# A change to a kernel

A Trainium2 kernel in raw Bass. Each change is traced through the code before it is run; then its result is given, and at the end why.

## The inputs

From the reference program:

~~~python
kernel_name = 'mk_gnn_resnorm_d1_gnn_r8_bcbf58'
_drawn_inputs = setup_inputs
def setup_inputs(seed: int=0):
    np.random.seed(seed)
    _w = jnp.asarray
    def _rec_inputs():
        import jax
        import jax.numpy as jnp
        _gk = jax.random.key(seed)
        x = -0.000202 + 1 * jax.random.normal(jax.random.fold_in(_gk, 1), (6250, 128), jnp.float32)
        src = jax.random.randint(jax.random.fold_in(_gk, 2), (200000,), 0, 6250, jnp.int32)
        dst = jnp.minimum((6250 * jax.random.uniform(jax.random.fold_in(_gk, 3), (200000,)) ** 2.0).astype(jnp.int32), 49999)
        _o = jnp.argsort(dst, stable=True)
        src = src[_o]
        dst = dst[_o]
        edge_attr_128 = -5.16925e-05 + 1.00005 * jax.random.normal(jax.random.fold_in(_gk, 11), (200000, 128), jnp.float32)
        return (x, src, dst, edge_attr_128)
    x, src, dst, edge_attr_128 = _rec_inputs()
    def _L0_gnn_setup():
        import jax, jax.numpy as jnp
        import numpy as np
        N = 6250
        E = 100000
        D = 128
        DE = 128
        L = 3
        key = jax.random.key(seed)
        ks = jax.random.split(key, 10)
        s = 0.05
        return dict(x=jax.random.normal(ks[0], (N, D), jnp.float32), edge_index=jax.random.randint(ks[1], (2, E), 0, N, jnp.int32), edge_attr=jax.random.normal(ks[2], (E, DE), jnp.float32), W=jax.random.normal(ks[3], (L, D, D), jnp.float32) * s, att_src=jax.random.normal(ks[4], (L, D), jnp.float32) * s, att_dst=jax.random.normal(ks[5], (L, D), jnp.float32) * s, W_e=jax.random.normal(ks[6], (L, DE, D), jnp.float32) * s, att_edge=jax.random.normal(ks[7], (L, D), jnp.float32) * s, bias=jnp.zeros((L, D), jnp.float32), ln_gamma=jnp.ones((L, D), jnp.float32), ln_beta=jnp.zeros((L, D), jnp.float32))
    _L0_gnn_all = _L0_gnn_setup()
    _L0_gnn_in = {k: v for k, v in _L0_gnn_all.items() if k in ('W', 'att_src', 'att_dst', 'W_e', 'att_edge', 'bias', 'ln_gamma', 'ln_beta')}
    del _L0_gnn_all
    return {'x': x, 'src': src, 'dst': dst, 'edge_attr_128': edge_attr_128, 'L0_gnn_W': _L0_gnn_in['W'], 'L0_gnn_att_src': _L0_gnn_in['att_src'], 'L0_gnn_att_dst': _L0_gnn_in['att_dst'], 'L0_gnn_W_e': _L0_gnn_in['W_e'], 'L0_gnn_att_edge': _L0_gnn_in['att_edge'], 'L0_gnn_bias': _L0_gnn_in['bias'], 'L0_gnn_ln_gamma': _L0_gnn_in['ln_gamma'], 'L0_gnn_ln_beta': _L0_gnn_in['ln_beta']}
def setup_inputs(seed=0):
    import zlib
    import numpy as np
    out = dict(_drawn_inputs(seed))
    spreads = {'L0_gnn_bias': (0.0, 0.1), 'L0_gnn_ln_gamma': (1.0, 0.2), 'L0_gnn_ln_beta': (0.0, 0.1)}
    factors = {'edge_attr_128': 3.713,
     'L0_gnn_att_dst': 51.869,
     'L0_gnn_W_e': 3.459,
     'L0_gnn_att_edge': 3.673}
    for name, (base, spread) in spreads.items():
        noise = np.random.default_rng([zlib.crc32(name.encode()), seed]).standard_normal(out[name].shape)
        drawn = base * np.exp(spread * noise) if base else spread * noise
        out[name] = jnp.asarray(drawn.astype(out[name].dtype))
    for name, factor in factors.items():
        out[name] = (out[name] * factor).astype(out[name].dtype)
    return out
~~~

## The kernel

This version passes the check below. Parts that the changes do not touch are left out, as marked.

~~~python
import numpy as np
import concourse.bass as bass
from concourse import mybir
from contextlib import ExitStack
FP32 = mybir.dt.float32
INT32 = mybir.dt.int32
BF16 = mybir.dt.bfloat16
ALU = mybir.AluOpType
ACT = mybir.ActivationFunctionType
AX = mybir.AxisListType
P = 128
N, E, D, L = 6250, 200000, 128, 3
# ... lines 13 to 71 left out
def build(nc, x, ei, chunk_last, edge_attr, w, wt, wet, att, params, out):
# ... lines 73 to 90 left out
    with ctx:
        sb, ps_, sem = tensors(ctx)
        banks = [ps_(f"bank{i}") for i in range(8)]
        ident = sb("ident", [P, P])
        identb = sb("identb", [P, P], BF16)
# ... lines 96 to 109 left out
        with ExitStack() as st:
# ... lines 111 to 220 left out
            t_stored = [sem("l_t_stored0"), sem("l_t_stored1")]
# ... lines 222 to 241 left out
            def bc_group(a, c):
                return a[:, bass.ds(c * CT, CT)].unsqueeze(2).broadcast_to([P, CT, D])
            def bc_param(l, c):
                return par[:, bass.ds(l, 1), c, :].broadcast_to([P, CT, D])
# ... lines 246 to 267 left out
            with nc.Block() as block:
# ... lines 269 to 474 left out
                        for k in range(slots):
                            if k % HG == 0:
                                pool.wait_ge(s["slots_free"], 2 * g + 1 + k // HG)
                                pool.sem_inc(s["pool_paused"], 1)
                            p.indirect_dma_start(ring[:, h * G + k, 0:ROW], None, table,
                                                 bass.IndirectOffsetOnAxis(ixs[:, h, k:k + 1], 0))\
                                .then_inc(tail_gathered if last and k >= HG else gathered[h], 16)
                    def layer_start(l):
                        pool.wait_ge(s["table_stored"], 16 * NQ * (l + 1))
                        pool.sem_inc(s["pool_paused"], 1)
                    p.iota(iota_row[:, :], [[1, P]], base=0, channel_multiplier=0,
                           allow_small_or_imprecise_dtypes=True).then_inc(z["consts_made"], 1)
                    p.iota(iota_col[:, :], [[1, 1]], base=0, channel_multiplier=1,
                           allow_small_or_imprecise_dtypes=True).then_inc(z["consts_made"], 1)
                    p.iota(vid[:, :], [[P, NBK]], base=0, channel_multiplier=1,
                           allow_small_or_imprecise_dtypes=True).then_inc(z["consts_made"], 1)
                    p.iota(vid2[:, :], [[G, NSB]], base=0, channel_multiplier=1,
                           allow_small_or_imprecise_dtypes=True).then_inc(z["consts_made"], 1)
                    p.iota(sel[:, :, 0:NSB], [[P, NBK], [-G, NSB]], base=0, channel_multiplier=1,
                           allow_small_or_imprecise_dtypes=True).then_inc(z["consts_made"], 1)
                    p.iota(sel[:, :, NSB:NU], [[P, NBK], [0, 1]], base=-VT, channel_multiplier=1,
                           allow_small_or_imprecise_dtypes=True).then_inc(z["consts_made"], 1)
                    p.memset(ones_row[:, :], 1.0).then_inc(z["consts_made"], 1)
                    p.memset(ones[:, :], 1.0).then_inc(z["consts_made"], 1)
                    p.memset(basis[:, :], -ALPHA).then_inc(z["consts_made"], 1)
                    p.memset(zeros[:, :], 0.0).then_inc(z["consts_made"], 1)
                    p.memset(ident[:, :], 0.0).then_inc(z["consts_made"], 1)
                    pool.wait_ge(z["consts_made"], 11)
                    p.affine_select(out=ident[:, :], in_=ident[:, :], compare_op=ALU.not_equal, fill=1.0,
                                    base=0, pattern=[[-1, P]], channel_multiplier=1).then_inc(z["consts_made"], 1)
                    p.affine_select(out=basis[:, :], in_=basis[:, :], compare_op=ALU.not_equal, fill=1.0 - ALPHA,
                                    base=0, pattern=[[-1, P]], channel_multiplier=1).then_inc(z["consts_made"], 1)
                    pool.wait_ge(z["consts_made"], 13)
                    p.affine_select(out=basis[:, :], in_=basis[:, :], compare_op=ALU.not_equal, fill=D ** -0.5,
                                    base=1 - P, pattern=[[0, P]], channel_multiplier=1).then_inc(z["consts_made"], 1)
                    pool.wait_ge(z["consts_made"], 14)
                    p.affine_select(out=basis[:, :], in_=basis[:, :], compare_op=ALU.not_equal, fill=0.0,
                                    base=1 - P, pattern=[[1, P]], channel_multiplier=0).then_inc(z["consts_made"], 1)
                    pool.wait_ge(z["chunks_known"], 1)
                    for i, (b0, b1) in enumerate(PASSES):
                        for b in range(b0, b1):
                            p.indirect_dma_start(eit[:, b, :], None, ei, bass.IndirectOffsetOnAxis(cvb[:, b:b + 1], 0))\
                                .then_inc(ints_gathered[i], 16)
                    layer_start(0)
                    for h in range(2):
                        superblock(0, 0, h)
                        for b in range(2):
                            pool.wait_ge(t_stored[b], 16 * ((h + 1) * (EPS_ // 2) + (EXTRA + 2 - b) // 2))
                        p.indirect_dma_start(traw[:, h, :], None, tnat, bass.IndirectOffsetOnAxis(cvi[:, h:h + 1], 0))\
                            .then_inc(t_first[h], 16)
                    with pool.Fori(1, NP2 - 1) as pr:
                        for h in range(2):
                            superblock(0, pr, h)
                    for h in range(2):
                        superblock(0, NP2 - 1, h, h == 1)
                    with pool.Fori(1, L) as l:
                        layer_start(l)
                        with pool.Fori(0, NP2 - 1) as pr:
                            for h in range(2):
                                superblock(l, pr, h)
                        for h in range(2):
                            superblock(l, NP2 - 1, h, h == 1)
                    pool.wait_ge(s["x_again"], 16)
                    pool.sem_inc(s["pool_paused"], 1)
                    with pool.Fori(0, NCK) as c:
                        p.tensor_tensor(group(xagain, c), group(xagain, c), bc_param(L - 1, 2), ALU.add)\
                            .then_inc(s["x_beta"], 1)
                    for j, (t0, n) in enumerate(QUADS):
                        pool.wait_ge(s["x_turned_kept"], L * NQ + j + 1)
                        if j >= 2:
                            pool.wait_ge(s["sums_made"], j - 1)
                        pool.sem_inc(s["pool_paused"], 1)
                        turned = xt[:, j % 2, 0:n * P].rearrange("p (t c) -> p t c", c=P)
                        p.tensor_tensor(xsq[j % 2][:, 0:n, :], turned, turned, ALU.mult).then_inc(s["turned_squared"], 1)
                @block.tensor
                def _(pe):
                    t = nc.tensor
                    words = [pe.alloc_register(f"word{k}") for k in range(NWORD)]
                    def pause():
                        pe.sem_inc(s["pe_paused"], 1)
                    def t_product(c, par, p=P):
                        pe.wait_ge(s["ea_kept"], c + 1)
                        pe.wait_ge(s["t_kept"], c)
                        for k in range(SUB):
                            last = t.matmul(banks[5][0:p, k * L:(k + 1) * L], eat[:, par, k * p:(k + 1) * p],
                                            vcol[:, :], start=True, stop=True)
                        last.then_inc(s["t_made"], 1)
                    def turn_group(c, jpar, gi, p=P, p_before=P):
                        if not isinstance(c, int) or c >= 2:
                            pe.wait_ge(s["ea_kept"], c - 1)
                        for k in range(SUB):
                            last = t.transpose(banks[6 + gi][:, k * p:(k + 1) * p],
                                               ea[0:p, jpar, gi * SUB + k, :], ident[0:p, 0:p])
                        last.then_inc(s["ea_turned"], 1)
                        if not isinstance(c, int) or c >= 1:
                            t_product(c - 1, 1 - gi, p_before)
                    def turn_item(j, jpar, loads):
                        pe.wait_ge(ea_loaded[jpar], 16 * loads)
                        rest, after_rest = (isinstance(j, int) and j == k for k in range(2))
                        for gi in range(NGRP):
                            turn_group(2 * j + gi, jpar, gi, RP if rest else P,
                                       RP if rest or (after_rest and gi == 0) else P)
                    def transform(l):
                        def product(j):
                            pe.wait_ge(s["x_turned_kept"], l * NQ + j + 1)
                            if isinstance(l, int) and j == 0:
                                pe.wait_ge(z["wx_made"], 1)
                            if isinstance(l, int) and j == 2:
                                pe.wait_ge(z["chunks_known"], 1)
                            if j >= 3:
                                pe.wait_ge(s["h_kept"], l * NQ + j - 2)
                            pause()
                            for k in range(QUADS[j][1]):
                                last = t.matmul(product_of(j, k), xt[:, j % 2, k * P:(k + 1) * P], wx[:, bass.ds(l, 1), :],
                                                start=True, stop=True)
                            last.then_inc(s["h_made"], 1)
                        for j, (t0, n) in enumerate(QUADS):
                            if isinstance(l, int):
                                for i, (first, _) in enumerate(X_PARTS):
                                    if first == t0:
                                        pe.wait_ge(x_loaded[i], 16)
                            else:
                                pe.wait_ge(s["u_made"], (l - 1) * NT + t0 + n)
                            if j >= 2:
                                pe.wait_ge(s["x_turned_kept"], l * NQ + j - 1)
                            pause()
                            for k in range(n):
                                last = t.transpose(banks[j % 2][:, k * P:(k + 1) * P], nodes[:, t0 + k, 0:D], ident[:, :])
                            last.then_inc(s["x_turned"], 1)
                            if j:
                                product(j - 1)
                        product(NQ - 1)
                        pe.wait_ge(s["h_kept"], (l + 1) * NQ)
                        pause()
                    def pick(B, bi, taken=None):
                        b0, n = BATCH[bi]
                        tiles = [pe.snap(tile_of(pe, words, b0 + k)) for k in range(n)]
                        pe.wait_ge(s["hot_t_made"], B + 2)
                        if bi == 0:
                            pe.wait_ge(s["d_taken"], taken + 1)
                        for k in range(n):
                            last = t.matmul(banks[2][:, (b0 + k) * 3:(b0 + k) * 3 + 3], hot_t[:, bi % 2, k * P:(k + 1) * P],
                                            dsplit[:, bass.ds(tiles[k], 1), :], start=True, stop=True)
                        last.then_inc(s["d_picked"], 1)
                    def chain(gu, h, n, edges=None):
                        back = brow if n == G else tbrow
                        pe.wait_ge(s["logits_cols"], gu + 1)
                        if edges is not None:
                            pe.wait_ge(s["ea_kept"], edges)
                        pause()
                        t.transpose(banks[6][0:n, 0:P], scol[:, 0:n], ident[:, :]).then_inc(s["logits_rows"], 1)
                        pe.wait_ge(s["prefix_max"], gu + 1)
                        pause()
                        t.transpose(banks[7][0:1, 0:n], fmax[0:n, P - 1:P], ident[0:n, 0:n]).then_inc(s["tails_row"], 1)
                        pe.wait_ge(s["carry_row"], gu + 1)
                        pause()
                        t.transpose(banks[6][0:n, 0:1], crow[:, h, 0:n], ident[0:1, 0:1]).then_inc(s["carry_cols"], 1)
                        pe.wait_ge(s["suffix_max"], gu + 1)
                        pause()
                        t.transpose(banks[7][0:1, 0:n], bmax[0:n, 0:1], ident[0:n, 0:n]).then_inc(s["heads_row"], 1)
                        pe.wait_ge(s["back_row"], gu + 1)
                        pause()
                        t.transpose(banks[6][0:n, 0:1], back[:, h, 1:n + 1], ident[0:1, 0:1]).then_inc(s["back_cols"], 1)
                        pe.wait_ge(s["w_rows"], gu + 1)
                        pe.wait_ge(s["maxima_made"], gu + 1)
                        pause()
                        t.transpose(banks[7][:, 0:n], wrow[0:n, :], ident[0:n, 0:n])
                        t.transpose(banks[7][:, n:2 * n], lastmax[0:n, :], ident[0:n, 0:n])
                        for k in range(L):
                            last = t.transpose(banks[7][:, (2 + k) * n:(3 + k) * n], tirow[0:n, h, k * P:(k + 1) * P],
                                               ident[0:n, 0:n])
                        last.then_inc(s["w_cols"], 1)
                        pe.wait_ge(s["w_cols"], gu + 1)
                        pe.sem_inc(s["struct_used"], 1)
                        pe.wait_ge(s["carry_factor"], gu + 1)
                        t.matmul(banks[6][:, 0:1], ones_row[:, :], drop[:, 1:2], start=True, stop=True)\
                            .then_inc(s["factor_spread"], 1)
                        if edges is not None:
                            pe.wait_ge(s["fcol_made"], gu + 1)
                        pause()
                    def visits(l, pr, h, q, edges, picks):
                        g = l * NSB + 2 * pr + h
                        nxt = (2 * pr + h + 1) * 2 * NWORD
                        for bi, (b0, n) in enumerate(BATCH):
                            B = l * DLAYER + (2 * pr + h + 1) * DSB + q * NBT + bi
# ... lines 660 to 705 left out
                    for l in range(L):
# ... lines 707 to 709 left out
                        last = t.matmul(banks[2][:, l * DC:(l + 1) * DC], bcol[:, l:l + 1].broadcast_to([P, P]),
# ... lines 711 to 731 left out
                    for b in range(NBK):
                        last = t.matmul(banks[4][:, 0:NU], cb[:, b:b + 1].broadcast_to([P, P]), sel[:, b, :],
# ... lines 734 to 743 left out
                    for l in range(1, L):
                        last = t.matmul(banks[3][:, (l - 1) * WXW:l * WXW],
                                        gb[:, l - 1, 1:2].broadcast_to([P, P]), wx[:, l, :], start=True, stop=True)
# ... lines 747 to 798 left out
                def _(act):
# ... lines 800 to 918 left out
                    act.dma_start(tnat[0:whole, :].rearrange("(c p) f -> p c f", p=P),
                                  zeros[:, :].unsqueeze(1).broadcast_to([P, NCH // P, L * P])).then_inc(z["t_cleared"], 16)
# ... lines 921 to 968 left out
                def _(dve):
# ... lines 970 to 1007 left out
                    def keep_h(l, j):
                        t0, n = QUADS[j]
                        if isinstance(l, int):
                            dve.wait_ge(s["h_made"], j + 1)
                            for k in range(0, n, 2):
                                m = min(2, n - k)
                                pair = banks[2 + 2 * (j % 3) + k // 2][:, 0:m * WXW].rearrange("p (t c) -> p t c", c=WXW)
                                last = v.tensor_tensor(hbuf[:, t0 + k:t0 + k + m, :], pair,
                                                       shift[:, 0:1, :].broadcast_to([P, m, WXW]), ALU.add)
# ... lines 1017 to 1178 left out
                    def visits(l, pr, h, q, picks):
# ... lines 1180 to 1193 left out
                        def one_hots(bi):
                            b0, n = BATCH[bi]
                            v.tensor_tensor(hot[:, b0 % 8:b0 % 8 + n, :], banks[1][:, 0:P].unsqueeze(1).broadcast_to([P, n, P]),
                                            rdcol[:, bass.ds(first + q * HG + b0, n)].unsqueeze(2).broadcast_to([P, n, P]),
# ... lines 1198 to 1301 left out
                    v.tensor_copy(bext[:, :, 0:DC], basis[:, 0:DC].unsqueeze(1).broadcast_to([P, L, DC]))
                    v.tensor_copy(identb[:, :], ident[:, :])
# ... lines 1304 to 1323 left out
                    link(v.tensor_tensor(cmp, vid[:, :].unsqueeze(2).broadcast_to([P, NBK, NT]),
                                         nrow[:, 1:NT + 1].unsqueeze(1).broadcast_to([P, NBK, NT]), ALU.is_ge))
# ... lines 1326 to 1329 left out
                    link(v.tensor_tensor(cmp2, vid2[:, :].unsqueeze(2).broadcast_to([G, NSB, NT]),
                                         nrow[0:G, 1:NT + 1].unsqueeze(1).broadcast_to([G, NSB, NT]), ALU.is_ge))
# ... lines 1332 to 1345 left out
                    def masks(i):
# ... lines 1347 to 1353 left out
                        link(v.tensor_tensor(rel, dst, n128[:, b0:b1].unsqueeze(2).broadcast_to([P, nb, P]), ALU.subtract))
# ... lines 1355 to 1472 left out
~~~

## The check

Each version is built for the chip and then run in the instruction-level simulator with its race detector on. The run must end, and the outputs must be finite and agree with the reference within bounds. A version can fail by a data race, a semaphore race, a deadlock, NaN or inf, wrong values, a read of memory that it has not written, or a refusal by the build. The simulator fills memory that was never written with NaN and refuses most reads of bytes that still belong to an earlier tile. The race detector takes semaphore waits and drains, with what follows from them, as order. Queue order serves between TensorE's matmuls and transposes, except in the row-tile case below; on another engine it does not order a compute instruction's write after an earlier compute instruction's read, whatever the distance. It also counts as data races, when nothing orders them, two engines on one PSUM bank and 32-partition quadrant, reads included; two matmuls from different row tiles of one tiling mode into one bank and quadrant; and two Pool instructions in which different Q7 cores both read or both write the same 16 partitions, the cores being counted from each operand's start partition. A wait on an engine's compute instruction covers its earlier compute instructions. Most reads of SBUF or PSUM bytes last written under another tensor's name are refused, padding included.

## Change 1, to the kernel above

~~~diff
--- before.py
+++ after.py
@@ -559,6 +559,9 @@
                             last = t.matmul(banks[5][0:p, k * L:(k + 1) * L], eat[:, par, k * p:(k + 1) * p],
                                             vcol[:, :], start=True, stop=True)
                         last.then_inc(s["t_made"], 1)
+                    def warm():
+                        t.matmul(banks[5][:, P:4 * P], identb[:, :], identb[:, :].unsqueeze(1).broadcast_to([P, 3, P]),
+                                 start=True, stop=True)
                     def turn_group(c, jpar, gi, p=P, p_before=P):
                         if not isinstance(c, int) or c >= 2:
                             pe.wait_ge(s["ea_kept"], c - 1)
@@ -574,6 +577,7 @@
                         for gi in range(NGRP):
                             turn_group(2 * j + gi, jpar, gi, RP if rest else P,
                                        RP if rest or (after_rest and gi == 0) else P)
+                            warm()
                     def transform(l):
                         def product(j):
                             pe.wait_ge(s["x_turned_kept"], l * NQ + j + 1)
~~~

### Trace

1. Hunk one defines `warm()`, a TensorE matmul into `banks[5][:, P:4 * P]`, fp32 columns 128 to 511 on all 128 partitions. Its stationary operand is `identb`, its moving operand `identb` broadcast to [P, 3, P]. It has `start=True, stop=True`, no wait and no increment. Hunk two calls `warm()` in `turn_item` after each `turn_group`, so NGRP times per item.

2. Is the matmul legal? The moving operand has 3 * 128 = 384 columns, within 512, and the output has 384 columns. Both operands are bf16 in SBUF and the output is a PSUM bank. Columns 128 to 511 occupy bytes 512 to 2047 of the 2 KiB bank, so the write stays inside it. A 3-D moving operand against a flat output already occurs in `t.matmul(product_of(j, k), ..., wx[:, bass.ds(l, 1), :], ...)`. Nothing printed makes the build refuse it.

3. Does `warm()` damage the data of `t_product`? That function writes `banks[5][0:p, k * L:(k + 1) * L]` for k in 0..SUB-1, with L = 3. Turning fills `banks[6 + gi][:, k * p:(k + 1) * p]`, so a full bank of 512 fp32 columns gives SUB at most 4, and the t columns end at 12 or earlier. These are disjoint from 128 to 511. The Trainium skill's PSUM page says a `start` matmul clears has_written bits over the bank and quadrants, not the data. Each t matmul is complete in itself with `start=True`, so no partial sum is lost. The values survive.

4. Who else uses bank 5 while `warm()` runs? First item, j = 0, gi = 0: `turn_group(0, ...)` issues transposes, increments `ea_turned` to 1, and calls no `t_product` since c is 0. `warm()` follows. For gi = 1, `turn_group(1, ...)` issues transposes, increments `ea_turned` to 2, then `t_product(0, ...)` waits `ea_kept` >= 1 and `t_kept` >= 0, writes bank 5 and increments `t_made` to 1. The next TensorE instruction is `warm()`.

5. What may happen after `t_made` reaches 1? The t values in bank 5 must leave through ScalarE or VectorE, as GpSimd and DMA have no PSUM access. That engine increments `t_kept` when done. `t_product(1)` waits `t_kept` >= 1, which protects the bank from the next product. `warm()` stands before that wait: no `wait_ge(s["t_kept"], ...)` precedes it for the product just issued.

6. Could the reader be held until `warm()` has finished? `t_made` sits on the last t matmul, before `warm()`, and a wait on it covers earlier instructions only. The first increment that could cover this `warm()` is `ea_turned` = 3, on the transposes of group 2. A reader that first waited for that value would be ordered, but the lines of the evacuation are left out, and the handshake `t_made` / `t_kept` shown here needs no such delay.

7. A middle trip: item j, gi = 0. `turn_group(2 * j)` waits `ea_kept` >= 2j - 1, transposes, then `t_product(2j - 1)` waits `t_kept` >= 2j - 1, writes and signals `t_made` = 2j. `warm()` then writes bank 5 while the consumer of product 2j - 1 is released. The same overlap recurs at gi = 1 and at the last item.

8. Does the disjointness of step 3 help? The check counts two engines on one bank and 32-partition quadrant as a race, reads included. The skill's PSUM page says the same of the chip: disjoint columns still collide, with wrong reads. `warm()` spans all four quadrants, so even a product of RP partitions shares a quadrant with it. TensorE queue order settles only `warm()` against the t matmuls.

9. Is `identb` written in time? `v.tensor_copy(identb[:, :], ident[:, :])` on VectorE writes it under that name. Whether TensorE waits for that copy before the first item lies in left-out lines; this stays a second, open exposure.

10. Could `warm()` hang anything? It neither waits nor increments, so no semaphore count shifts.

11. Weighing: the shape, data and semaphore questions close, `identb` stays open, and the fault that the printed handshake supports is the unsequenced TensorE write to bank 5 right after `t_made`, against the evacuating read. Only an unseen extra wait in the reader would order it. The forecast is a PSUM bank conflict, reported as a data race.

Verdict before the run: it fails with a data race (chance of passing: 9 in 100).

### Result

The version failed with a data race.

~~~text
PsumBankConflict: PSUM bank conflict (core 0): Activation READ(bank5) and the earlier PE WRITE(bank5) both use PSUM bank 5, partitions 0-31, and nothing orders them: the earlier instruction is PE instruction #130 and engine Activation is only synchronized with PE instructions through #129.
Prior Instruction I-9492 :  PE Matmult out=[dt.float32@bank5_set+128:[[512, 128], [1, 384]]] in=[dt.bfloat16@identb_set:[[128, 128], [0, 3], [1, 128]], dt.bfloat16@identb_set:[[128, 128], [1, 128]]] start_tensor_calc=True stop_tensor_calc=True tile_size=(128, 128) tile_position=(0, 0) 
Current Instruction I-19265 : ACT Activation wait:S[l_t_stored0]>=0 out=[dt.float32@tcol_set:[[48, 40], [1, 4], [8, 3]]] in=[dt.float32@bank5_set:[[512, 40], [1, 12]], 0, 1, 0] func=ActivationFunctionType.Copy  update:S[l_t_kept]++1
~~~

## Trying a fix

Steps 5 and 7 found it: PE #130 is `warm()`'s 384-column write to `bank5`, Activation's `l_t_kept` read is synchronized only through #129. The repair must put the write after the `t_kept` wait and before the increment of `t_made`; `t_product` has that place.

~~~diff
--- before.py
+++ after.py
@@ -556,4 +556,5 @@
                         pe.wait_ge(s["ea_kept"], c + 1)
                         pe.wait_ge(s["t_kept"], c)
+                        warm()
                         for k in range(SUB):
                             last = t.matmul(banks[5][0:p, k * L:(k + 1) * L], eat[:, par, k * p:(k + 1) * p],
@@ -578,5 +579,4 @@
                             turn_group(2 * j + gi, jpar, gi, RP if rest else P,
                                        RP if rest or (after_rest and gi == 0) else P)
-                            warm()
                     def transform(l):
                         def product(j):
~~~

The wait on `t_kept` puts `warm()` after the previous evacuation, and `t_made` on the last t matmul covers it for the next one. Columns 128 to 511 stay clear of the t values, and no semaphore count changes. Products made outside `turn_item`, if any, now also carry a warm matmul. Left-out users of bank 5 and the readiness of `identb` remain the risks; the first run reported neither, so a pass is likely. Chance of passing: 85 in 100.

The patched version passed the check.

The pass confirms that bank 5 has no unordered read once `warm()` stands between the `t_kept` wait and the `t_made` increment; the patched version was not run on a chip. The patch cures the fault. It gives up the `warm()` after group 0, which makes no product, and it puts the other calls behind the two waits of `t_product`. A `t_kept` wait for 2 * j + gi before the old call is another place; it is untested, and whether it could hang rests on left-out lines. The "must" of the try is too strict: a bank and quadrant that no other engine touches unordered would also serve. The first run did report one left-out user of bank 5, Activation's read; it says nothing of others.

## Why change 1 failed

The rule that decides is one bank and one 32-partition quadrant for two engines, from the check and the PSUM page of the Trainium skill. Before the change, `t_kept` ordered each product after the previous copy and `t_made` released the next copy, with no bank 5 write printed between them. A chip would be harmed when the accesses overlap: that page measured `PSUM_COLLISION` and mostly wrong data, disjoint columns included.

The trace in hindsight. Steps 4, 5, 7 and 8 decided it, and they hold for the printed lines. Step 3's bound of 12 columns matches the message's `[1, 12]`. Step 6 calls `ea_turned` = 3 the first increment that could cover `warm()`; that rests on left-out lines, since the callers of `turn_item` and what they issue between items are not printed. The message settles step 6's doubt about an extra wait in the reader: there was none covering that matmul. Step 9's second exposure, `identb`, is settled by the passing run for the patched version, where `warm()` first reads it after `pe.wait_ge(s["ea_kept"], c + 1)`.

To carry over. When a filler matmul is added to a PSUM bank and quadrant that another engine drains, check that waits order it after the previous drain and before the next one, as they do here between the wait for the one and the increment that releases the other; disjoint columns do not help.
